# Earlier fallback-flag evaluation, and relaxed waits around the two layer boundaries of a raw Bass SAGE + MoE kernel

A Trainium2 kernel in raw Bass, reviewed for correctness before it was run.

## The reference

~~~python
import numpy as np
import jax
import jax.numpy as jnp
def _softmax(x, axis=-1):
    return jax.nn.softmax(x, axis=axis)
def _gelu(x):
    return jax.nn.gelu(x, approximate=True)
def _silu(x):
    return jax.nn.silu(x)
def _sigmoid(x):
    return jax.nn.sigmoid(x)
def _layernorm(x, axis=-1, eps=1e-05):
    m = jnp.mean(x, axis=axis, keepdims=True)
    v = jnp.var(x, axis=axis, keepdims=True)
    return (x - m) / jnp.sqrt(v + eps)
def _scatter_add(tgt, idx, src, axis=0):
    return tgt.at[idx].add(src)
def _segment_sum(src, seg, n):
    return jax.ops.segment_sum(src, seg, n)
kernel_name = 'mk_gnn_ffn_d1_gnn_r32_8581ef'
def setup_inputs(seed: int=0):
    np.random.seed(seed)
    _w = jnp.asarray
    def _rec_inputs():
        import jax
        import jax.numpy as jnp
        _gk = jax.random.key(seed)
        x = -0.0003713 + 1 * jax.random.normal(jax.random.fold_in(_gk, 1), (3125, 256), jnp.float32)
        src = jax.random.randint(jax.random.fold_in(_gk, 2), (50000,), 0, 3125, jnp.int32)
        dst = jax.random.randint(jax.random.fold_in(_gk, 3), (50000,), 0, 3125, jnp.int32)
        _o = jnp.argsort(dst, stable=True)
        src = src[_o]
        dst = dst[_o]
        return (x, src, dst)
    x, src, dst = _rec_inputs()
    def _L0_gnn_setup():
        import jax, jax.numpy as jnp
        import numpy as np
        N = 50000
        E = 12500
        D_IN = 256
        D_HID = 256
        D_OUT = 256
        def _sage_conv(x, edge_index, W_l, W_r, b):
            src, dst = (edge_index[0], edge_index[1])
            msgs = x[src]
            agg_sum = jax.ops.segment_sum(msgs, dst, num_segments=x.shape[0])
            deg = jax.ops.segment_sum(jnp.ones((edge_index.shape[1],), x.dtype), dst, num_segments=x.shape[0])
            agg = agg_sum / jnp.maximum(deg, 1.0)[:, None]
            return agg @ W_l + x @ W_r + b
        key = jax.random.key(seed)
        ks = jax.random.split(key, 8)
        x = jax.random.normal(ks[0], (N, D_IN), dtype=jnp.float32)
        edge_index = jax.random.randint(ks[1], (2, E), 0, N, dtype=jnp.int64)
        def glorot(k, fan_in, fan_out):
            lim = float(np.sqrt(6.0 / (fan_in + fan_out)))
            return jax.random.uniform(k, (fan_in, fan_out), jnp.float32, -lim, lim)
        return {'x': x, 'edge_index': edge_index, 'W1_l': glorot(ks[2], D_IN, D_HID), 'W1_r': glorot(ks[3], D_IN, D_HID), 'b1': jnp.zeros((D_HID,), jnp.float32), 'W2_l': glorot(ks[4], D_HID, D_OUT), 'W2_r': glorot(ks[5], D_HID, D_OUT), 'b2': jnp.zeros((D_OUT,), jnp.float32)}
    _L0_gnn_all = _L0_gnn_setup()
    _L0_gnn_in = {k: v for k, v in _L0_gnn_all.items() if k in ('W1_l', 'W1_r', 'b1', 'W2_l', 'W2_r', 'b2')}
    del _L0_gnn_all
    def _L0_ffn_setup():
        import jax, jax.numpy as jnp
        import numpy as np
        NUM_EXPERTS = 8
        TOP_K = 2
        B, S, D = (8, 256, 256)
        def _moe(tokens, router_w, w1, b1, w2, b2):
            N = tokens.shape[0]
            E = router_w.shape[0]
            logits = tokens.astype(jnp.float32) @ router_w.astype(jnp.float32).T
            probs = jax.nn.softmax(logits, axis=-1)
            rw, re = jax.lax.top_k(probs, TOP_K)
            if TOP_K > 1:
                rw = rw / jnp.maximum(rw.sum(-1, keepdims=True), 1e-12)
            rw = rw.astype(tokens.dtype)
            combine = jnp.zeros((N, E), tokens.dtype).at[jnp.arange(N)[:, None], re].set(rw)
            out = tokens
            for e in range(E):
                h = jax.nn.gelu(tokens @ w1[e] + b1[e], approximate=False)
                y = h @ w2[e] + b2[e]
                out = out + combine[:, e:e + 1] * y
            return out
        key = jax.random.key(seed)
        ks = jax.random.split(key, 4)
        scale = 1.0 / np.sqrt(D).astype(np.float32)
        return {'input_embeddings': jax.random.normal(ks[0], (B, S, D), jnp.float32), 'router_w': jax.random.normal(ks[1], (NUM_EXPERTS, D), jnp.float32) * scale, 'w1': jax.random.normal(ks[2], (NUM_EXPERTS, D, D), jnp.float32) * scale, 'b1': jnp.zeros((NUM_EXPERTS, D), jnp.float32), 'w2': jax.random.normal(ks[3], (NUM_EXPERTS, D, D), jnp.float32) * scale, 'b2': jnp.zeros((NUM_EXPERTS, D), jnp.float32)}
    _L0_ffn_all = _L0_ffn_setup()
    _L0_ffn_in = {k: v for k, v in _L0_ffn_all.items() if k in ('router_w', 'w1', 'b1', 'w2', 'b2')}
    del _L0_ffn_all
    return {'x': x, 'src': src, 'dst': dst, 'L0_gnn_W1_l': _L0_gnn_in['W1_l'], 'L0_gnn_W1_r': _L0_gnn_in['W1_r'], 'L0_gnn_b1': _L0_gnn_in['b1'], 'L0_gnn_W2_l': _L0_gnn_in['W2_l'], 'L0_gnn_W2_r': _L0_gnn_in['W2_r'], 'L0_gnn_b2': _L0_gnn_in['b2'], 'L0_ffn_router_w': _L0_ffn_in['router_w'], 'L0_ffn_w1': _L0_ffn_in['w1'], 'L0_ffn_b1': _L0_ffn_in['b1'], 'L0_ffn_w2': _L0_ffn_in['w2'], 'L0_ffn_b2': _L0_ffn_in['b2']}
def reference(x, src, dst, L0_gnn_W1_l, L0_gnn_W1_r, L0_gnn_b1, L0_gnn_W2_l, L0_gnn_W2_r, L0_gnn_b2, L0_ffn_router_w, L0_ffn_w1, L0_ffn_b1, L0_ffn_w2, L0_ffn_b2):
    import jax
    import jax.numpy as jnp
    def _L0_gnn_ref(x, edge_index, W1_l, W1_r, b1, W2_l, W2_r, b2):
        import jax, jax.numpy as jnp
        import numpy as np
        N = 50000
        E = 12500
        D_IN = 256
        D_HID = 256
        D_OUT = 256
        def _sage_conv(x, edge_index, W_l, W_r, b):
            src, dst = (edge_index[0], edge_index[1])
            msgs = x[src]
            agg_sum = jax.ops.segment_sum(msgs, dst, num_segments=x.shape[0])
            deg = jax.ops.segment_sum(jnp.ones((edge_index.shape[1],), x.dtype), dst, num_segments=x.shape[0])
            agg = agg_sum / jnp.maximum(deg, 1.0)[:, None]
            return agg @ W_l + x @ W_r + b
        h = _sage_conv(x, edge_index, W1_l, W1_r, b1)
        h = jax.nn.relu(h)
        out = _sage_conv(h, edge_index, W2_l, W2_r, b2)
        return out
    def _L0_ffn_ref(input_embeddings, router_w, w1, b1, w2, b2):
        import jax, jax.numpy as jnp
        import numpy as np
        NUM_EXPERTS = 8
        TOP_K = 2
        B, S, D = (8, 256, 256)
        def _moe(tokens, router_w, w1, b1, w2, b2):
            N = tokens.shape[0]
            E = router_w.shape[0]
            logits = tokens.astype(jnp.float32) @ router_w.astype(jnp.float32).T
            probs = jax.nn.softmax(logits, axis=-1)
            rw, re = jax.lax.top_k(probs, TOP_K)
            if TOP_K > 1:
                rw = rw / jnp.maximum(rw.sum(-1, keepdims=True), 1e-12)
            rw = rw.astype(tokens.dtype)
            combine = jnp.zeros((N, E), tokens.dtype).at[jnp.arange(N)[:, None], re].set(rw)
            out = tokens
            for e in range(E):
                h = jax.nn.gelu(tokens @ w1[e] + b1[e], approximate=False)
                y = h @ w2[e] + b2[e]
                out = out + combine[:, e:e + 1] * y
            return out
        b, s, d = input_embeddings.shape
        tokens = input_embeddings.reshape(b * s, d)
        return _moe(tokens, router_w, w1, b1, w2, b2).reshape(b, s, d)
    edge_index = jnp.stack([src, dst])
    x = x + _L0_gnn_ref(_layernorm(x, axis=-1), edge_index, L0_gnn_W1_l, L0_gnn_W1_r, L0_gnn_b1, L0_gnn_W2_l, L0_gnn_W2_r, L0_gnn_b2)
    x = x + _L0_ffn_ref(_layernorm(x, axis=-1)[None], L0_ffn_router_w, L0_ffn_w1, L0_ffn_b1, L0_ffn_w2, L0_ffn_b2)[0]
    return x
_drawn_inputs = setup_inputs
def setup_inputs(seed=0):
    import zlib
    import numpy as np
    out = dict(_drawn_inputs(seed))
    spreads = {'L0_gnn_b1': (0.0, 0.1),
     'L0_gnn_b2': (0.0, 0.1),
     'L0_ffn_b1': (0.0, 0.378),
     'L0_ffn_b2': (0.0, 0.1)}
    factors = {}
    for name, (base, spread) in spreads.items():
        noise = np.random.default_rng([zlib.crc32(name.encode()), seed]).standard_normal(out[name].shape)
        drawn = base * np.exp(spread * noise) if base else spread * noise
        out[name] = jnp.asarray(drawn.astype(out[name].dtype))
    for name, factor in factors.items():
        out[name] = (out[name] * factor).astype(out[name].dtype)
    return out
~~~

## The kernel before

This version passed the check below.

Parts that the change does not touch are left out, as marked.

~~~python
from contextlib import ExitStack
import concourse.bass as bass
from concourse import mybir
F32 = mybir.dt.float32
F16 = mybir.dt.float16
I32 = mybir.dt.int32
U32 = mybir.dt.uint32
ALU = mybir.AluOpType
ACT = mybir.ActivationFunctionType
AX = mybir.AxisListType
RMAX = bass.bass_isa.ReduceOp.max
P = 128
EPS = 1e-5
EXPONENT_AT = 23
def build(nc, x, src, dst, w1l, w1r, b1, w2l, w2r, b2, router_w, ew1, eb1, ew2, eb2, out):
    N, D = x.shape
    E = src.shape[0]
    KD = D // P
    NT = -(-N // P)
    LAST = N - (NT - 1) * P
    WD = 4
    KEYS = NT * WD
    GW = 8
    HALF = 4
    TILE_GROUPS = P // (GW * WD)
    NW = -(-N // (GW * WD)) * GW
    NGROUP = NW // GW
    WPP = 112
    NG = NW // WPP
    PARTS = ((0, 4), (4, NG))
    RUN = 125
    FIRSTS = 4
    CHUNK = FIRSTS * RUN
    NCH = E // CHUNK
    ALL_COLS = 400
    ALL_ROWS = E // ALL_COLS
    AC = NT * P
    NE = router_w.shape[0]
    TOPK = 2
    BATCH = 4
    AHEAD = BATCH - 1
    NB = (NT + AHEAD) // BATCH
    RING8 = 2 * BATCH
    REGION = N + P + (-(N + P)) % 16
    MAX_TILES = (TOPK * N) // P + NE
    MIN_TILES = (TOPK * N) // P
    YS_TILES = MAX_TILES + 1
    SPARE = YS_TILES - MIN_TILES
    MIN_PAIRS = (TOPK * N) // P // 2
    NTAB = MAX_TILES + 6
# ... lines 51 to 53 left out
    with ExitStack() as ctx:
        def sb(name, shape, dt):
            return ctx.enter_context(nc.sbuf_tensor(name, shape, dt))
        def sem(name):
            return ctx.enter_context(nc.semaphore(name))
        bank = [ctx.enter_context(nc.psum_tensor(f"bank{i}", [P, 512], F32)) for i in range(4, 8)]
        counts_ps = ctx.enter_context(nc.psum_tensor("counts_ps", [P, 4, 512], F32))
        z1_dram = nc.dram_tensor("z1_dram", (NT * P, D), F32, kind="Internal").ap()
        z2_dram = nc.dram_tensor("z2_dram", (NT * P, D), F32, kind="Internal").ap()
        y2_dram = nc.dram_tensor("y2_dram", (NT * P, 2 * D), F16, kind="Internal").ap()
        u_dram = nc.dram_tensor("u_dram", (NT * P, D), F32, kind="Internal").ap()
        xs_dram = nc.dram_tensor("xs_dram", (NE * REGION, D), F32, kind="Internal").ap()
        ys_dram = nc.dram_tensor("ys_dram", ((YS_TILES + SPARE) * P, D), F32, kind="Internal").ap()
# ... lines 67 to 102 left out
        STEP = 4
        STEPS = ALL_COLS // STEP
# ... lines 105 to 189 left out
        FREE_TILES = 2 * KD * D // P
# ... lines 191 to 242 left out
        RING = 3
# ... lines 244 to 256 left out
        S = {n: sem(n) for n in names}
        NQ = 5
# ... lines 259 to 282 left out
        def _(sp):
            sp.dma_start(dchunk, chunks).then_inc(S["edges_in"], 16)
            sp.dma_start(dnext[0:NCH - 1, 0:1], chunks[1:NCH, 0:1]).then_inc(S["edges_in"], 16)
            sp.dma_start(xt[:, :], x[0:P, :]).then_inc(S["x_in"], 16)
            for to, (l, r) in ((w, (w1l, w1r)), (w2_early, (w2l, w2r))):
                sp.dma_start(to[:, :, 0:D], l.rearrange("(k p) n -> p k n", p=P)).then_inc(S["w_in"], 16)
# ... lines 289 to 291 left out
            sp.wait_ge(S["normed"], 1)
            sp.dma_start(xt[:, :], x[P:2 * P, :]).then_inc(S["x_in"], 16)
            with sp.Fori(1, NT - 2) as t:
                sp.wait_ge(S["normed"], t + 1)
                sp.dma_start(xt[:, :], tile_rows(x, t + 1)).then_inc(S["x_in"], 16)
                sp.wait_ge(S["z1_in"], t)
                sp.dma_start(tile_rows(z1_dram, t - 1), zt[:, :]).then_inc(S["z_out"], 16)
            sp.wait_ge(S["pad_ok"], 1)
            sp.dma_start(xt[0:LAST, :], x[(NT - 1) * P:N, :]).then_inc(S["x_in"], 16)
            for t in range(NT - 3, NT):
                sp.wait_ge(S["z1_in"], t + 1)
                sp.dma_start(z1_dram[t * P:(t + 1) * P, :], zt[:, :]).then_inc(S["z_out"], 16)
            sp.wait_ge(S["flag_out"], 1)
            with sp.If(sp.value_load(flag_i[0:1, 0:1], min_val=0, max_val=1) == 1):
                sp.wait_ge(S["projected"], NT)
                sp.wait_ge(S["adj_in"], NGROUP)
                sp.dma_start(edge_i, dst.rearrange("(p c) -> p c", c=ALL_COLS)).then_inc(S["all_in"], 16)
                sp.wait_ge(S["all_free"], 1)
                sp.dma_start(edge_i, src.rearrange("(p c) -> p c", c=ALL_COLS)).then_inc(S["all_in"], 16)
                sp.wait_ge(S["all_done"], 1)
            sp.wait_ge(S["projected"], NT)
            sp.dma_start(w[:, :, 0:D], w2l.rearrange("(k p) n -> p k n", p=P)).then_inc(S["w_in"], 16)
            sp.dma_start(w[:, :, D:2 * D], w2r.rearrange("(k p) n -> p k n", p=P)).then_inc(S["w_in"], 16)
            sp.wait_ge(S["z_out"], 16 * NT)
            sp.dma_start(zi[:, :], z1_dram[0:P, :]).then_inc(S["z_in"], 16)
            with sp.Fori(0, NT - 1) as t:
                sp.wait_ge(S["h_in"], t + 1)
                sp.dma_start(zi[:, :], tile_rows(z1_dram, t + 1)).then_inc(S["z_in"], 16)
                sp.wait_ge(S["yz_in"], t + 1 + NT)
                sp.dma_start(tile_rows(z2_dram, t), zt[:, :]).then_inc(S["y2_out"], 16)
                sp.dma_start(tile_rows(y2_dram, t), yo[:, :]).then_inc(S["y2_out"], 16)
            y2v = y2_dram.rearrange("(t p) c -> p t c", p=P)
            def y2_chunk(c):
                sp.dma_start(y[:, NT // NQ * c:NT // NQ * (c + 1), 0:2 * D], y2v[:, NT // NQ * c:NT // NQ * (c + 1), :]
                             ).then_inc(y2_in[c], 16)
            sp.wait_ge(S["y2_out"], 32 * (NT - 1))
            sp.wait_ge(S["agg"], NT)
            for c in range(NQ - 1):
                y2_chunk(c)
            sp.wait_ge(S["h_in"], NT)
            sp.dma_start(zi[:, :], z2_dram[0:P, :]).then_inc(S["z_in"], 16)
            sp.dma_start(xt[:, :], x[0:P, :]).then_inc(S["x_in"], 16)
            sp.wait_ge(S["yz_in"], 2 * NT)
            sp.dma_start(z2_dram[(NT - 1) * P:, :], zt[:, :]).then_inc(S["y2_out"], 16)
            sp.dma_start(y2_dram[(NT - 1) * P:, :], yo[:, :]).then_inc(S["y2_out"], 16)
            sp.wait_ge(S["y2_out"], 32 * NT)
            y2_chunk(NQ - 1)
            for k in range(KD):
                sp.dma_start(rw_t[:, k, :], router_w[:, k * P:(k + 1) * P].rearrange("e p -> p e")
                             ).then_inc(S["rw_in"], 16)
            def node_tile(t):
                sp.wait_ge(S["zx_taken"], t + 1)
                sp.dma_start(zi[:, :], tile_rows(z2_dram, t + 1)).then_inc(S["z_in"], 16)
                sp.dma_start(xt[:, :], tile_rows(x, t + 1)).then_inc(S["x_in"], 16)
                sp.wait_ge(S["u_ready"], t + 1)
                sp.dma_start(tile_rows(u_dram, t), uo).then_inc(S["u_out"], 16)
            with sp.Fori(0, FREE_TILES) as t:
                node_tile(t)
            with sp.Fori(0, NE) as e:
                node_tile(e + FREE_TILES)
                sp.wait_ge(S["agg"], NT + FREE_TILES)
                for to, w_e in ((ew1_sb, ew1), (ew2_sb, ew2)):
                    sp.dma_start(to[:, bass.ds(e, 1), :].rearrange("p a (k n) -> p (a k) n", n=D),
                                 w_e[bass.ds(e, 1), :, :].rearrange("a (k p) n -> p (a k) n", p=P)
                                 ).then_inc(S["ew_in"], 16)
# ... lines 357 to 360 left out
            sp.wait_ge(S["zx_taken"], NT - 1)
            sp.dma_start(zi[:, :], z2_dram[(NT - 1) * P:, :]).then_inc(S["z_in"], 16)
            sp.dma_start(xt[0:LAST, :], x[(NT - 1) * P:N, :]).then_inc(S["x_in"], 16)
            for t in range(NT - 2, NT):
                sp.wait_ge(S["u_ready"], t + 1)
# ... lines 366 to 377 left out
            for q in range(2):
                sp.wait_ge(scattered[q], 16 * TOPK * len(range(q, NT, 2)))
            load_pair(0, first_rows)
            end = sp.value_load(ends_i[0:1, 0:1], min_val=MIN_TILES * P, max_val=YS_TILES * P)
# ... lines 382 to 406 left out
            for q in range(RING):
                sp.wait_ge(sum_out_of[q], 16 * len(range(q, NT, RING)))
        @block.gpsimd
        def _(pool):
            g = nc.gpsimd
            g.iota(wstart, [[WD, NW]], base=0, channel_multiplier=0).then_inc(S["iota"], 1)
            g.iota(wlo_i, [[WD * WPP, NG]], base=0, channel_multiplier=WD).then_inc(S["iota"], 1)
            g.iota(iota_4[:, :, :], [[1, P], [0, HALF]], base=1, channel_multiplier=0,
                   allow_small_or_imprecise_dtypes=True).then_inc(S["iota"], 1)
            pool.wait_ge(S["consts"], 1)
            g.affine_select(out=ident[:, :], in_=ident[:, :], compare_op=ALU.not_equal, fill=1.0, base=0,
                            pattern=[[-1, P]], channel_multiplier=1).then_inc(S["iota"], 1)
            pool.wait_ge(S["chunk_ix"], 1)
            for part, (lo, hi) in enumerate(PARTS):
                for k in range(lo, hi):
                    g.indirect_dma_start(crow[:, k, :], None, runs_of_dst,
                                         bass.IndirectOffsetOnAxis(ap=row_u[:, k:k + 1], axis=0)
                                         ).then_inc(chunk_in[part], 16)
            for part, (lo, hi) in enumerate(PARTS):
                pool.wait_ge(S["start_ix"], part + 1)
                for k in range(lo, hi):
                    for r, v in ((run_d, runs_dst), (run_s, runs_src)):
                        g.indirect_dma_start(r[:, k, :], None, v,
                                             bass.IndirectOffsetOnAxis(ap=start_u[:, k:k + 1], axis=1)
                                             ).then_inc(run_in[part], 16)
            with pool.Fori(0, NT) as t:
                pool.wait_ge(S["var_in"], t + 1)
                g.tensor_tensor(stat[:, 8:9], stat[:, 9:10], stat[:, 10:11], ALU.pow).then_inc(S["pool_step"], 1)
                pool.wait_ge(S["pool_step"], t + 1)
                g.tensor_tensor(stat[:, 13:14], stat[:, 8:9], stat[:, 12:13], ALU.mult).then_inc(S["rstd_in"], 1)
            pool.wait_ge(S["flag_in"], len(PARTS))
            g.partition_all_reduce(flag_all[:, :], flag[:, :], P, RMAX).then_inc(S["flag_all"], 1)
            pool.wait_ge(S["agg"], 1)
            g.iota(iota_ei, [[1, NE]], base=0, channel_multiplier=0).then_inc(S["iota"], 1)
            g.iota(iota_j, [[1, NTAB]], base=0, channel_multiplier=0).then_inc(S["iota"], 1)
            pool.wait_ge(S["tri_in"], 1)
            g.affine_select(out=node[:, NB * BATCH - 1:], in_=node[:, NB * BATCH - 1:], compare_op=ALU.is_ge, fill=0.0,
                            base=LAST - 1, pattern=[[0, 1]], channel_multiplier=-1).then_inc(S["iota"], 1)
            g.affine_select(out=tri, in_=tri, compare_op=ALU.is_gt, fill=0.0, base=0,
                            pattern=[[1, P]], channel_multiplier=-1).then_inc(S["iota"], 1)
            def root(t):
                pool.wait_ge(S["var_in"], t + NT + 1)
                g.tensor_tensor(stat[:, 8:9], stat[:, 9:10], stat[:, 10:11], ALU.pow).then_inc(S["rstd_in"], 1)
            def scatter(i, s, rows=P, first=False):
                pool.wait_ge(S["slots"], i * 2 + (s // BATCH + 1))
                pool.sem_inc(S["pool_held"], 1)
                for k in range(TOPK):
                    g.indirect_dma_start(xs_dram, bass.IndirectOffsetOnAxis(
                        ap=slot_u[s // BATCH][0:rows, s % BATCH * TOPK + k:s % BATCH * TOPK + k + 1], axis=0),
                        tok[(s + RING8 - AHEAD) % RING8][0:rows, :], None).then_inc(scattered[(s + 1) % 2], 16)
                if not first:
                    last = s % 2
                    pool.wait_ge(scattered[last], (i * BATCH + ((s - BATCH) // 2 + 1)) * (16 * TOPK))
                    pool.sem_inc(S["tok_free"], 1)
            def turn_of_tiles(i, first=False):
                for r in range(1, RING8 + 1):
                    root(i * RING8 + r)
                    for s in {1: (), RING8: (RING8 - 2, RING8 - 1)}.get(r, (r - 2,)):
                        if s >= AHEAD or not first:
                            scatter(i, s, first=first and s == AHEAD)
            pool.sem_inc(S["tok_free"], RING8)
            root(0)
            turn_of_tiles(0, True)
            with pool.Fori(1, (NT - 1) // RING8) as i:
                turn_of_tiles(i)
            for q in range(BATCH):
                scatter(NB // 2, q, LAST if q == BATCH - 1 else P)
            pool.wait_ge(S["table"], 1)
            pool.wait_ge(S["ys_padded"], 16)
            pairs = pool.value_load(npair_i[0:1, 0:1], min_val=MIN_PAIRS, max_val=(MAX_TILES + 1) // 2)
            with pool.Fori(0, pairs) as i:
                for h in range(2):
                    pool.wait_ge(S["ye_in"], i * 2 + h + 3)
                    pool.dma_start(ys_dram[bass.ds((i * 2 + h) * P, P), :], ye[h]).then_inc(ye_out[h], 16)
            for h in range(2):
                pool.wait_ge(ye_out[h], pairs * 16)
            def gather(t, s):
                pool.wait_ge(S["gix_in"], t + 1)
                pool.sem_inc(S["pool_held"], 1)
                for k in range(TOPK):
# ... lines 487 to 523 left out
        def _(dve):
# ... lines 525 to 568 left out
            v.tensor_reduce(scl[:, 3:4], bank[1][:, 0:D], AX.X, ALU.max)
            v.tensor_reduce(scl[:, 4:5], b1sq, AX.X, ALU.add).then_inc(S["wsum"], 1)
            dve.wait_ge(S["wroot"], 1)
            root = scl[:, 8:13]
# ... lines 573 to 583 left out
            for part, (lo, hi) in enumerate(PARTS):
# ... lines 585 to 596 left out
                v.scalar_tensor_tensor(flag[0:WPP, 2 + lo:2 + hi], rel[:, g_, RUN - 1:RUN].rearrange("p g a -> p (g a)"),
                                       float(WD), not_end[:, g_], ALU.is_lt, ALU.mult).then_inc(S["flag_in"], 1)
            for part, (lo, hi) in enumerate(PARTS):
                m, at = (hi - lo) * WPP, lo * WPP
                dve.wait_ge(S["keys_tr"], part + 1)
# ... lines 602 to 609 left out
            def stats(t):
                dve.wait_ge(S["x_in"], 16 * (t + 1))
                link(v.bn_stats(stat[:, 0:6], xt[:, :]))
                dve.sem_inc(S["held"], 1)
                link(v.bn_aggr(stat[:, 6:8], stat[:, 0:6]))
                v.tensor_scalar(stat[:, 12:13], stat[:, 6:7], -1.0, None, ALU.mult)
                v.tensor_scalar(stat[:, 9:10], stat[:, 7:8], EPS, None, ALU.add).then_inc(S["var_in"], 1)
            def split_y(t, out_, scale, bias=None):
                dve.wait_ge(S["hi_in"], t + 1)
                last = v.scalar_tensor_tensor(out_[0], bank[1][:, 0:D], scale, out_[1], ALU.mult, ALU.subtract)
                if bias is not None:
                    last = v.tensor_tensor(zt[:, :], bank[1][:, D:2 * D], bias, ALU.add)
                last.then_inc(S["yz_in"], 1)
            def yrow(t):
                return (y[:, bass.ds(t, 1), 0:D].rearrange("p a n -> p (a n)"),
                        y[:, bass.ds(t, 1), D:2 * D].rearrange("p a n -> p (a n)"))
            s1 = scl_i[:, 8:9].bitcast(F32)
            s2 = scl_i[:, 9:10].bitcast(F32)
            i1 = scl_i[:, 10:11].bitcast(F32)
            i2 = scl_i[:, 11:12].bitcast(F32)
            def phase1(t, first=False, groups=TILE_GROUPS):
                stats(t)
                for q in range(groups):
                    group = t * TILE_GROUPS + q
                    if first and q < 2:
                        group_onehots_now(group, q % 2)
                    else:
                        group_onehots(dve, group, q % 2)
                    if q == min(2, groups - 1) and not first:
                        split_y(t - 1, yrow(t - 1), s1)
            phase1(0, True)
            dve.wait_ge(S["deg_counted"], 1)
            v.memset(adj[:, :, NW * WD:AC], 0.0)
            phase1(1)
            per = 2
            with dve.Fori(2, NT - 1) as t:
                start = count[0]
                base[0] = (t - 2) * per
                phase1(t)
                assert count[0] - start == per
            base[0] = 0
            count[0] += per * (NT - 4)
            dve.wait_ge(S["nrm_tr"], NT - 1)
            link(v.memset(xt[:, :], 0.0))
            v.memset(stat[:, 11:12], 0.0).then_inc(S["pad_ok"], 1)
            phase1(NT - 1, groups=NGROUP - (NT - 1) * TILE_GROUPS)
            split_y(NT - 1, yrow(NT - 1), s1)
            dve.wait_ge(S["flag_all"], 1)
            link(v.tensor_reduce(flag_all[:, 15:16], flag_all[:, 0:2 + NG], AX.X, ALU.max))
            v.tensor_copy(flag_i[:, 0:1], flag_all[:, 15:16]).then_inc(S["flag_out"], 1)
            dve.wait_ge(S["flag_out"], 1)
            with dve.If(dve.value_load(flag_i[0:1, 0:1], min_val=0, max_val=1) == 1):
                n = [0]
                def then(ins, at=0):
                    n[0] += 1
                    ins.then_inc(S["all_keys"], 1)
                    dve.wait_ge(S["all_keys"], at + n[0])
                dve.wait_ge(S["projected"], NT)
                dve.wait_ge(S["z_out"], 16 * NT)
                dve.wait_ge(S["counted"], NGROUP)
                dve.wait_ge(S["all_in"], 16)
                then(v.memset(zero_h, 0.0))
                then(v.memset(window_at, 0.0))
                v.tensor_copy(edge_dst, edge_i).then_inc(S["all_free"], 1)
                dve.wait_ge(S["all_in"], 32)
                then(v.tensor_scalar(edge_rel.bitcast(I32), edge_i, P - 1, None, ALU.bitwise_and))
                then(v.tensor_scalar(edge_key.bitcast(I32), edge_i, P.bit_length() - 1, None, ALU.logical_shift_right))
                then(v.tensor_scalar(edge_lo, edge_rel.bitcast(I32), 1.0, None, ALU.add))
# ... lines 678 to 700 left out
            dve.wait_ge(S["deg_counted"], 1)
            link(v.tensor_scalar(rdeg1[:, :], bank[2][:, 0:NT], 1.0, None, ALU.max))
            link(v.reciprocal(rdeg[:, :], rdeg1[:, :]))
            link(v.tensor_scalar(rdeg1[:, :], rdeg[:, :], i1, None, ALU.mult))
            def phase2(t, s):
                dve.wait_ge(S["z_in"], 16 * (t + 1))
                link(v.tensor_tensor(zi[:, :], zi[:, :], b1b[:, :], ALU.add))
                dve.wait_ge(S["agg"], t + 1)
                d = rdeg1[:, bass.ds(t, 1)]
                link(v.scalar_tensor_tensor(zi[:, :], counts_ps[:, s, 0:D], d, zi[:, :], ALU.mult, ALU.add))
                dve.wait_ge(S["nrm_tr"], t + NT)
                v.scalar_tensor_tensor(nrm[:, :], counts_ps[:, s, D:2 * D], d, zi[:, :], ALU.mult, ALU.add
                                       ).then_inc(S["h_in"], 1)
            def phase2_split(t, first=False):
                if first:
                    dve.wait_ge(S["z_out"], 16 * NT)
                else:
                    dve.wait_ge(S["y2_out"], 32 * t)
                split_y(t + NT, (yo[:, 0:D], yo[:, D:2 * D]), s2, b2b[:, :])
            phase2(0, 0)
# ... lines 721 to 746 left out
            def x2_and_norm(t, s, k, alone=False):
                dve.wait_ge(S["z_in"], 16 * (t + 1 + NT))
                dve.wait_ge(S["x_in"], 16 * (t + 1 + NT))
                if not alone:
                    dve.wait_ge(S["u_ready"], t)
                v.tensor_tensor(zt[:, :], zi[:, :], xt[:, :], ALU.add).then_inc(S["zx_taken"], 1)
                dve.wait_ge(S["zx_taken"], t + 1)
                dve.wait_ge(S["agg"], t + 1 + NT)
                d = rdeg[:, bass.ds(t, 1)]
                link(v.scalar_tensor_tensor(zt[:, :], counts_ps[:, s, 0:D], d, zt[:, :], ALU.mult, ALU.add))
# ... lines 757 to 773 left out
            def choose(j):
# ... lines 775 to 779 left out
                for q in range(BATCH):
                    last = v.max(mx[:, q, :], lg[:, q, :])
                link(last)
                v.tensor_tensor(less, mx, mx[:, :, 0:1].to_broadcast((P, BATCH, NE)), ALU.subtract
# ... lines 784 to 798 left out
                dve.wait_ge(S["expd"], j + 1)
                link(v.tensor_reduce(esum, ex, AX.X, ALU.add))
                link(v.reciprocal(resum, esum))
                link(v.tensor_tensor(prob, ex[:, :, 0:TOPK], each(resum, TOPK), ALU.mult))
                link(v.tensor_reduce(esum, prob, AX.X, ALU.add))
                link(v.tensor_scalar(esum, esum, 1e-12, None, ALU.max))
                link(v.reciprocal(resum, esum))
                v.tensor_tensor(coef[:, bass.ds(j * BATCH, BATCH), :], prob, each(resum, TOPK), ALU.mult)
            def place(j, s):
                dve.wait_ge(S["prefix"], j + 1)
                link(v.tensor_tensor(pos, bank[3][:, 0:BATCH * NE].rearrange("p (t e) -> p t e", e=NE),
                                     base_e.rearrange("p (a e) -> p a e", a=1).to_broadcast((P, BATCH, NE)), ALU.add))
                v.tensor_tensor(base_e, base_e, bank[3][:, BATCH * NE:(BATCH + 1) * NE], ALU.add)
                for k in range(TOPK):
                    last = v.tensor_tensor(posm.rearrange("p (t k) e -> p t k e", k=TOPK)[:, :, k, :],
                                           mask.rearrange("p (t k) e -> p t k e", k=TOPK)[:, :, k, :], pos, ALU.mult)
                link(last)
                link(v.tensor_reduce(slot_f, posm, AX.X, ALU.add))
                v.tensor_copy(slots[:, bass.ds(j * BATCH * TOPK, BATCH * TOPK)], slot_f)
                v.tensor_copy(slot_u[s], slot_f).then_inc(S["slots"], 1)
            dve.wait_ge(S["y2_out"], 32 * NT)
            x2_and_norm(0, 0, 0, True)
            with dve.Fori(0, (NT - 1) // RING8) as i:
                start = count[0]
                base[0] = i * PER3
                for r in range(1, RING8 + 1):
                    x2_and_norm(i * RING8 + r, r % 2, r % RING8)
                    for half in range(2):
                        if r == half * BATCH + 1:
                            choose(i * 2 + half)
                        if r == half * BATCH + 2:
                            place(i * 2 + half, half)
                assert count[0] - start == PER3, count[0] - start
            base[0] = 0
            count[0] += PER3 * ((NT - 1) // RING8 - 1)
            choose(NB - 1)
            place(NB - 1, 0)
            dve.wait_ge(S["agg"], 2 * NT)
            v.memset(zero_t, 0.0).then_inc(S["zeros"], 1)
            v.tensor_copy(end_i, base_e).then_inc(S["ends"], 1)
# ... lines 839 to 852 left out
            link(v.tensor_tensor(past_all, jf.rearrange("p (a j) -> p a j", a=1).to_broadcast(shape),
                                 cum[3][:, 0:NE - 1].rearrange("p (e a) -> p e a", a=1).to_broadcast(shape), ALU.is_ge))
            v.tensor_reduce(tab_e, past_all.rearrange("p e j -> p j e"), AX.X, ALU.add)
            link(v.tensor_tensor(stay_all, past_all,
                                 jump[:, 0:NE - 1].rearrange("p (e a) -> p e a", a=1).to_broadcast(shape), ALU.mult))
            link(v.tensor_reduce(stay, stay_all.rearrange("p e j -> p j e"), AX.X, ALU.add))
            link(v.scalar_tensor_tensor(tab_r, jf, float(P), stay, ALU.mult, ALU.add))
            link(v.tensor_scalar(stay, jf, total, None, ALU.is_lt))
# ... lines 861 to 887 left out
            def hidden(i, es):
                for h in range(2):
                    dve.wait_ge(S["hid"], i * 2 + h + 1)
                    v.tensor_tensor(hb[h], counts_ps[:, 2 + h, 0:D], ew(eb_sb, es[h], 0), ALU.add
                                    ).then_inc(S["hb_in"], 1)
            def result(i, es, first=False):
                for h in range(2):
                    dve.wait_ge(S["ye_ps"], i * 2 + h + 1)
# ... lines 896 to 905 left out
            def indices(t, s):
                link(v.tensor_copy(gix[:, s, :], slots_y[:, bass.ds(t + AHEAD, 1), :].rearrange("p a k -> p (a k)")))
                v.memset(stat[:, 14:15], 0.0).then_inc(S["gix_in"], 1)
            def combine(t, s, turn, more=True, first=False):
                dve.wait_ge(yg_in[s], turn * (16 * TOPK) + 16 * TOPK)
                dve.wait_ge(ug_in[s], turn * 16 + 16)
# ... lines 912 to 938 left out
        def _(pe):
# ... lines 940 to 967 left out
            def transposes(t):
                for k in range(KD):
                    last = te.transpose(bank[0][:, k * P:(k + 1) * P], nrm[:, k * P:(k + 1) * P], ident[:, :])
                last.then_inc(S["nrm_tr"], 1)
            def project_half(t, k, first=False, layer1=False):
                if k == 0:
                    pe.wait_ge(S["nrm_t_in"], t + 1)
                    if not first:
                        pe.wait_ge(S["yz_in"], t)
                        if layer1:
                            pe.wait_ge(S["z1_in"], t)
                last = te.matmul(bank[1][:, :], nrm_t[:, k * P:(k + 1) * P], w[:, k, :],
                                 start=(k == 0), stop=(k == KD - 1))
                if k == KD - 1:
                    last.then_inc(S["projected"], 1)
            def project(t, layer1=False):
                for k in range(KD):
                    project_half(t, k, False, layer1)
            def counts(group, slot, fresh):
                if fresh:
                    pe.wait_ge(S["scaled"], 1)
                else:
                    pe.wait_ge(S["adj_in"], group - 1)
                group_counts(pe, group, slot)
            def phase1(t, first=False, groups=TILE_GROUPS):
                for q in range(groups):
                    counts(t * TILE_GROUPS + q, q % 2, first and q < 2)
                    if q == 1:
                        pe.wait_ge(S["normed"], t + 1)
                        if not first:
                            pe.wait_ge(S["nrm_t_in"], t)
                        transposes(t)
                    if q >= 2:
                        project_half(t, q - 2, first, True)
                if groups == 2:
                    project(t, True)
            phase1(0, True)
            with pe.Fori(1, NT - 1) as t:
                phase1(t)
            phase1(NT - 1, groups=NGROUP - (NT - 1) * TILE_GROUPS)
            def aggregate(t, s, mid=None, at=NT // 3, mid2=None, ready=None):
                for b in range(NT):
                    if ready is not None:
                        ready(b)
                    if mid is not None and b == at:
                        mid()
                    if mid2 is not None and b == NT - 2:
                        mid2()
                    last = te.matmul(counts_ps[:, s, :], adj[:, b, bass.ds(t * P, P)], y[:, b, :],
                                     start=(b == 0), stop=(b == NT - 1))
                last.then_inc(S["agg"], 1)
            def phase2(t, s, fresh=False, first=False):
                if not fresh:
                    pe.wait_ge(S["h_in"], t - 1)
                def mid():
                    pe.wait_ge(S["h_in"], t)
                    pe.wait_ge(S["nrm_t_in"], t + NT - 1)
                    transposes(t + NT - 1)
                aggregate(t, s, None if first else mid)
                if not first:
                    project(t + NT - 1)
            pe.wait_ge(S["flag_out"], 1)
            with pe.If(pe.value_load(flag_i[0:1, 0:1], min_val=0, max_val=1) == 1):
                pe.wait_ge(S["adj_in"], NGROUP)
                pe.sem_inc(S["all_counted"], 2)
                with pe.Fori(0, NW) as wi:
                    pe.wait_ge(S["all_kept"], wi + 1)
                    pe.wait_ge(S["all_onehot"], wi * STEPS + 1)
                    te.matmul(counts_ps[:, 0, 0:KEYS], zero_h, all_iota[:, 0:KEYS], start=True, stop=False)
                    with pe.Fori(0, STEPS // 2) as i:
                        for q in range(2):
                            pe.wait_ge(S["all_onehot"], wi * STEPS + i * 2 + (q + 1))
                            for c in range(STEP):
                                last = te.matmul(counts_ps[:, 0, 0:KEYS], all_src[:, q, c, :],
                                                 all_key[:, q, c, :], start=False, stop=False)
                            last.then_inc(S["all_counted"], 1)
                    te.matmul(counts_ps[:, 0, 0:KEYS], zero_h, all_iota[:, 0:KEYS], start=False, stop=True
                              ).then_inc(S["all_window"], 1)
                pe.wait_ge(S["all_kept"], NW + 1)
                with pe.Fori(0, NT) as t:
                    for b in range(NT):
                        last = te.matmul(bank[2][:, bass.ds(t, 1)], adj[:, b, bass.ds(t * P, P)], one_h[:, :],
                                         start=(b == 0), stop=(b == NT - 1))
                    last.then_inc(S["all_degrees"], 1)
            pe.wait_ge(S["w_in"], 128)
            pe.wait_ge(S["adj_in"], NGROUP)
            pe.wait_ge(S["yz_in"], NT)
            pe.wait_ge(S["z1_in"], NT)
            phase2(0, 0, True, True)
            phase2(1, 1, True)
            phase2(2, 0)
            with pe.Fori(1, NT // 2) as i:
                for q in range(2):
                    phase2(i * 2 + (q + 1), (q + 1) % 2)
            pe.wait_ge(S["h_in"], NT)
            pe.wait_ge(S["nrm_t_in"], 2 * NT - 1)
            transposes(2 * NT - 1)
            project(2 * NT - 1)
            def route(t, k, step, read=None):
                if step == 0:
                    pe.wait_ge(S["normed"], t + 1 + NT)
                    pe.wait_ge(S["nrm_t_in"], t + 2 * NT)
                    for c in range(KD):
                        last = te.transpose(bank[0][:, c * P:(c + 1) * P], tok[k][:, c * P:(c + 1) * P], ident[:, :])
                    last.then_inc(S["nrm_tr"], 1)
                if step == 1:
# ... lines 1074 to 1089 left out
            def first_reads(b):
                if b % (NT // NQ) == 0:
                    pe.wait_ge(y2_in[b // (NT // NQ)], 16)
            aggregate(0, 0, ready=first_reads)
            pe.wait_ge(S["rw_in"], 16 * KD)
            pe.wait_ge(S["iota"], 8)
            with pe.Fori(0, (NT - 1) // RING8) as i:
                for r in range(1, RING8 + 1):
                    pe.wait_ge(S["sums_free"], i * RING8 + r)
                    read = i * 2 + (r + 2) // BATCH
                    aggregate(i * RING8 + r, r % 2,
                              lambda: route(i * RING8 + (r - 1), r - 1, 0), NT - 7,
                              lambda: route(i * RING8 + (r - 1), r - 1, 1, read))
# ... lines 1103 to 1152 left out
        def _(act):
# ... lines 1154 to 1162 left out
            def high(t, to, scale):
                act.wait_ge(S["projected"], t + 1)
                a.activation(to, bank[1][:, 0:D], ACT.Copy, scale=scale).then_inc(S["hi_in"], 1)
            def phase1(t, first=False, groups=TILE_GROUPS):
                for q in range(groups):
                    if q == 0:
# ... lines 1169 to 1180 left out
                    if q == groups - 1:
                        act.wait_ge(S["projected"], t + 1)
                        if not first:
                            act.wait_ge(S["z_out"], 16 * t)
                        a.activation(zt[:, :], bank[1][:, D:2 * D], ACT.Copy).then_inc(S["z1_in"], 1)
                        high(t, y[:, bass.ds(t, 1), D:2 * D].rearrange("p a n -> p (a n)"),
                             scl_i[:, 8:9].bitcast(F32))
# ... lines 1188 to 1190 left out
            phase1(NT - 1, groups=NGROUP - (NT - 1) * TILE_GROUPS)
            act.wait_ge(S["flag_out"], 1)
            with act.If(act.value_load(flag_i[0:1, 0:1], min_val=0, max_val=1) == 1):
                act.sem_inc(S["all_kept"], 1)
# ... lines 1195 to 1200 left out
                act.sem_inc(S["all_done"], 1)
            def phase2(t, first=False):
                turn(t + NT, ACT.Relu)
                if not first:
                    act.wait_ge(S["y2_out"], 32 * t)
                high(t + NT, yo[:, D:2 * D], scl_i[:, 9:10].bitcast(F32))
            phase2(0, True)
# ... lines 1208 to 1246 left out
_INS = ["x", "src", "dst", "L0_gnn_W1_l", "L0_gnn_W1_r", "L0_gnn_b1", "L0_gnn_W2_l", "L0_gnn_W2_r", "L0_gnn_b2",
        "L0_ffn_router_w", "L0_ffn_w1", "L0_ffn_b1", "L0_ffn_w2", "L0_ffn_b2"]
def kernel(**inputs):
# ... lines 1250 to 1255 left out
    for name in _INS:
        a = _np.ascontiguousarray(inputs[name])
        arrays[f"in_{name}"] = a
        args.append(nc.dram_tensor(f"in_{name}", a.shape, _mybir.dt.from_np(a.dtype), kind="ExternalInput").ap())
    out = nc.dram_tensor("out_0", arrays["in_x"].shape, F32, kind="ExternalOutput").ap()
# ... lines 1261 to 1265 left out
~~~

## The change

The change takes the decision between the fast adjacency build and the all-edges fallback off the layer boundary. GpSimd reduces the flag before its per-tile loop, and Vector publishes `flag_out` after the first tile. Layer-1 aggregation on the TensorEngine starts on the 24 tiles already known to be ready and waits for the last one only at its own matmul. At the next boundary the reload of `y` becomes one sequence behind a single `y2_out` wait, and waits implied by others are dropped.

~~~diff
--- before.py
+++ after.py
@@ -319,24 +319,19 @@
                 sp.dma_start(zi[:, :], tile_rows(z1_dram, t + 1)).then_inc(S["z_in"], 16)
                 sp.wait_ge(S["yz_in"], t + 1 + NT)
                 sp.dma_start(tile_rows(z2_dram, t), zt[:, :]).then_inc(S["y2_out"], 16)
                 sp.dma_start(tile_rows(y2_dram, t), yo[:, :]).then_inc(S["y2_out"], 16)
-            y2v = y2_dram.rearrange("(t p) c -> p t c", p=P)
-            def y2_chunk(c):
-                sp.dma_start(y[:, NT // NQ * c:NT // NQ * (c + 1), 0:2 * D], y2v[:, NT // NQ * c:NT // NQ * (c + 1), :]
-                             ).then_inc(y2_in[c], 16)
-            sp.wait_ge(S["y2_out"], 32 * (NT - 1))
-            sp.wait_ge(S["agg"], NT)
-            for c in range(NQ - 1):
-                y2_chunk(c)
-            sp.wait_ge(S["h_in"], NT)
-            sp.dma_start(zi[:, :], z2_dram[0:P, :]).then_inc(S["z_in"], 16)
-            sp.dma_start(xt[:, :], x[0:P, :]).then_inc(S["x_in"], 16)
             sp.wait_ge(S["yz_in"], 2 * NT)
             sp.dma_start(z2_dram[(NT - 1) * P:, :], zt[:, :]).then_inc(S["y2_out"], 16)
             sp.dma_start(y2_dram[(NT - 1) * P:, :], yo[:, :]).then_inc(S["y2_out"], 16)
             sp.wait_ge(S["y2_out"], 32 * NT)
-            y2_chunk(NQ - 1)
+            y2v = y2_dram.rearrange("(t p) c -> p t c", p=P)
+            for c in range(NQ):
+                sp.dma_start(y[:, NT // NQ * c:NT // NQ * (c + 1), 0:2 * D], y2v[:, NT // NQ * c:NT // NQ * (c + 1), :]
+                             ).then_inc(y2_in[c], 16)
+                if c == 0:
+                    sp.dma_start(zi[:, :], z2_dram[0:P, :]).then_inc(S["z_in"], 16)
+                    sp.dma_start(xt[:, :], x[0:P, :]).then_inc(S["x_in"], 16)
             for k in range(KD):
                 sp.dma_start(rw_t[:, k, :], router_w[:, k * P:(k + 1) * P].rearrange("e p -> p e")
                              ).then_inc(S["rw_in"], 16)
             def node_tile(t):
@@ -428,15 +423,15 @@
                     for r, v in ((run_d, runs_dst), (run_s, runs_src)):
                         g.indirect_dma_start(r[:, k, :], None, v,
                                              bass.IndirectOffsetOnAxis(ap=start_u[:, k:k + 1], axis=1)
                                              ).then_inc(run_in[part], 16)
+            pool.wait_ge(S["flag_in"], len(PARTS))
+            g.partition_all_reduce(flag_all[:, :], flag[:, :], P, RMAX).then_inc(S["flag_all"], 1)
             with pool.Fori(0, NT) as t:
                 pool.wait_ge(S["var_in"], t + 1)
                 g.tensor_tensor(stat[:, 8:9], stat[:, 9:10], stat[:, 10:11], ALU.pow).then_inc(S["pool_step"], 1)
                 pool.wait_ge(S["pool_step"], t + 1)
                 g.tensor_tensor(stat[:, 13:14], stat[:, 8:9], stat[:, 12:13], ALU.mult).then_inc(S["rstd_in"], 1)
-            pool.wait_ge(S["flag_in"], len(PARTS))
-            g.partition_all_reduce(flag_all[:, :], flag[:, :], P, RMAX).then_inc(S["flag_all"], 1)
             pool.wait_ge(S["agg"], 1)
             g.iota(iota_ei, [[1, NE]], base=0, channel_multiplier=0).then_inc(S["iota"], 1)
             g.iota(iota_j, [[1, NTAB]], base=0, channel_multiplier=0).then_inc(S["iota"], 1)
             pool.wait_ge(S["tri_in"], 1)
@@ -639,8 +634,11 @@
                         split_y(t - 1, yrow(t - 1), s1)
             phase1(0, True)
             dve.wait_ge(S["deg_counted"], 1)
             v.memset(adj[:, :, NW * WD:AC], 0.0)
+            dve.wait_ge(S["flag_all"], 1)
+            link(v.tensor_reduce(flag_all[:, 15:16], flag_all[:, 0:2 + NG], AX.X, ALU.max))
+            v.tensor_copy(flag_i[:, 0:1], flag_all[:, 15:16]).then_inc(S["flag_out"], 1)
             phase1(1)
             per = 2
             with dve.Fori(2, NT - 1) as t:
                 start = count[0]
@@ -653,11 +651,8 @@
             link(v.memset(xt[:, :], 0.0))
             v.memset(stat[:, 11:12], 0.0).then_inc(S["pad_ok"], 1)
             phase1(NT - 1, groups=NGROUP - (NT - 1) * TILE_GROUPS)
             split_y(NT - 1, yrow(NT - 1), s1)
-            dve.wait_ge(S["flag_all"], 1)
-            link(v.tensor_reduce(flag_all[:, 15:16], flag_all[:, 0:2 + NG], AX.X, ALU.max))
-            v.tensor_copy(flag_i[:, 0:1], flag_all[:, 15:16]).then_inc(S["flag_out"], 1)
             dve.wait_ge(S["flag_out"], 1)
             with dve.If(dve.value_load(flag_i[0:1, 0:1], min_val=0, max_val=1) == 1):
                 n = [0]
                 def then(ins, at=0):
@@ -815,9 +810,8 @@
                 link(last)
                 link(v.tensor_reduce(slot_f, posm, AX.X, ALU.add))
                 v.tensor_copy(slots[:, bass.ds(j * BATCH * TOPK, BATCH * TOPK)], slot_f)
                 v.tensor_copy(slot_u[s], slot_f).then_inc(S["slots"], 1)
-            dve.wait_ge(S["y2_out"], 32 * NT)
             x2_and_norm(0, 0, 0, True)
             with dve.Fori(0, (NT - 1) // RING8) as i:
                 start = count[0]
                 base[0] = i * PER3
@@ -1015,16 +1009,20 @@
                         mid2()
                     last = te.matmul(counts_ps[:, s, :], adj[:, b, bass.ds(t * P, P)], y[:, b, :],
                                      start=(b == 0), stop=(b == NT - 1))
                 last.then_inc(S["agg"], 1)
+            def last_tile_in(b):
+                if b == NT - 1:
+                    pe.wait_ge(S["yz_in"], NT)
+                    pe.wait_ge(S["z1_in"], NT)
             def phase2(t, s, fresh=False, first=False):
                 if not fresh:
                     pe.wait_ge(S["h_in"], t - 1)
                 def mid():
                     pe.wait_ge(S["h_in"], t)
                     pe.wait_ge(S["nrm_t_in"], t + NT - 1)
                     transposes(t + NT - 1)
-                aggregate(t, s, None if first else mid)
+                aggregate(t, s, None if first else mid, ready=last_tile_in if fresh and first else None)
                 if not first:
                     project(t + NT - 1)
             pe.wait_ge(S["flag_out"], 1)
             with pe.If(pe.value_load(flag_i[0:1, 0:1], min_val=0, max_val=1) == 1):
@@ -1050,10 +1048,8 @@
                                          start=(b == 0), stop=(b == NT - 1))
                     last.then_inc(S["all_degrees"], 1)
             pe.wait_ge(S["w_in"], 128)
             pe.wait_ge(S["adj_in"], NGROUP)
-            pe.wait_ge(S["yz_in"], NT)
-            pe.wait_ge(S["z1_in"], NT)
             phase2(0, 0, True, True)
             phase2(1, 1, True)
             phase2(2, 0)
             with pe.Fori(1, NT // 2) as i:
~~~

## The check

The check is the build for the chip, then a run in the instruction-level simulator with its race detector on. The run must end, and the outputs must be finite and agree with the reference within bounds. The ways it can end:

A. it passes
B. a data race: two accesses to the same memory (SBUF, PSUM or DRAM) that nothing orders, a PSUM bank conflict among them
C. a semaphore race: a wait that different increments can meet, or an increment or clear that is not ordered with a wait and can change what the wait sees
D. deadlock or hang: instructions wait on each other for ever, whether the build finds the cycle, the simulator stops, or the run times out
E. NaN or inf turns up in an output or on the way
F. wrong values: finite, but they differ from the reference by more than the check allows
G. a read of memory that was never written or still holds another tile's data, or an access out of bounds
H. the build refuses the kernel: no space, an operand or instruction that the hardware rules do not allow, or a check of the builder such as low-precision accumulation
I. the chip stops the program with an error

## The review, before the run

Numbers used: NT = 25, NGROUP = 98, two groups in the last tile, NQ = 5, five tiles per chunk.

**Early `flag_out`, the largest risk.** It used to follow `split_y(NT - 1, ...)`, so SP, PE and ACT inherited "Vector has finished phase 1" from it. That is gone, so each engine needs its own ordering.
- PE: `aggregate(0, ...)` reads `y[:, b, :]`. The last `project(t, True)` has t = 24 and runs `pe.wait_ge(S["yz_in"], t)`, which covers tiles 0..23. `split_y` first waits on `hi_in`, so ACT's half of each tile is covered too. Tile 24 is covered by `last_tile_in` at b = 24.
- Bank 1: ACT's read for `z1_in` must end before `project(NT)` overwrites the bank. `z1_in` >= 25 is still awaited inside `phase2(0)`, before that project.
- `counts_ps` slot 0: `pe.wait_ge(S["adj_in"], NGROUP)` stays ahead of the aggregation. The late phase-1 readers of PSUM use bank 1, a different bank.
- SP: `w` is reloaded after `projected` >= 25. `zi` is loaded after `z_out` >= 16*25, hence after `z1_in` 25 and after the last counts matmuls. The only phase-1 Vector work possibly still running there is the last `split_y`, on `y` and bank 1.
- ACT: its first layer-2 writes follow `nrm_tr` and `projected` beyond 25, which PE issues only after the waits above.
- GpSimd: `agg` >= 1 still implies `yz_in` 25, because the wait precedes the matmul that carries the increment.

**Flag reduction moved ahead of the Pool loop.** `flag_in` reaches 2 in Vector's loop over `PARTS`, before `phase1(0, True)`. That loop consumes gathers which Pool has already issued, and Pool's visible code supplies nothing else to it. Vector's wait on `flag_all` sits after tile 0, whose `rstd_in` Pool produces just after the reduction. No cycle.

**Link counter.** One `link` moves ahead of the Fori. The body still has two links (`bn_stats`, `bn_aggr`), so `per = 2` holds. The trips are 2..23, that is 22, and `per * (NT - 4)` adds the other 21. The absolute count stays consistent.

**Second boundary on SP.** The explicit `agg` >= 25 and `h_in` >= 25 waits are gone. `yz_in` >= 50 implies them by semaphores: Vector waits for `agg` 25 before `h_in` 25. PE waits for `h_in` 25 before the last transposes. Then follow `nrm_tr`, `nrm_t_in`, `projected` 50, `hi_in` 50 and `yz_in` 50. So all readers of `y` and `zi` are done when the chunks and the new `zi` arrive. `y2_out` >= 800 covers both stores of all 25 tiles. Each chunk has its own `y2_in[c]`, matching `first_reads`.

**Removed Vector wait on `y2_out`.** `x2_and_norm(0)` overwrites `zt`, which the last `z2_dram` store reads. Its `z_in` wait is 16*26. That increment belongs to the `zi` load, which SP issues after `y2_out` >= 800. Ordered through SP. `x_in` also reaches 16*26.

**Deadlock at the tail.** SP now waits for `yz_in` 50 directly. That needs `z_in` 400, issued in the SP loop at t = 23, and `y2_out` 768, from that loop's stores. Neither depends on the chunks.

**Numerics and shapes.** The arithmetic, operands, dtypes and accumulation order are unchanged. Sorted random edges average 64 per four-node window against a run of 125, so the fallback should stay untaken.

**Least trust.** The allocations of `flag` and `flag_all`, and the writers of flag columns 0 and 1, are not shown. If `flag_all` shared bytes with early phase-1 scratch, or those columns were written after `flag_in`, the earlier reduction would race. The unchanged wait on `flag_in` suggests both columns are complete by then.

A 0.87, B 0.06, C 0.01, D 0.02, E 0.005, F 0.015, G 0.01, H 0.005, I 0.005

Forecast: A.

## The result

The version passed the check.

## Which parts matter

Each of these was run through the same check:

- the change without its part at lines 323 to 333 (from `y2v = y2_dram.rearrange("(t p) c -> p t c", p=P)`) of the kernel before: failed with a data race ("RaceCondition: Single-core race (core 0) / WRITE(zt) without proper synchronization with prior op READ(zt) that updates y2_out to 784, but this WRITE only waited on y2_out >= 768. The prior op is SDMA packets on HWDGE queue of SP (qSPDynamicHW) engines 0,1,2,3,4,5,6,7,8,9,10,11,12,13,14,15 (#139 on engine 0). / Prior Instruction I-165 :  SP DMACopy wait:S[yz_in]>=50 out=[dt.float32@z2_dram_set+786432:[[256, 128], [1, 256]]] in=[dt.float32@zt_set:[[256, 128], [1, 256]]] queue=qSPDynamicHW mode=Copy oob_is_err=True cce_op=AluOpType.bypass single_packet=Fal")
- the change without its part at lines 437 to 643 (from `pool.wait_ge(S["flag_in"], len(PARTS))`) of the kernel before: deadlocked ("DeadlockException: Deadlock detected! / simulate(): machine quiescent with 9 timeline(s) still parked — deadlock: /   core 0 I-100: parked on SemWait { wait: SyncWait { sync_type: semaphore, id: 153, ant_name: Some("flag_out"), wait_mode: sem_ge_imm, wait_value: Some(1), wait_reg: None }, receive_overhead_ns: 0 }")

## Why

The passing run and the two leave-out runs fix the main points. The remaining places rest on reading the code.

**`zt` at the second boundary (decided by a run).** The last `z2_dram` store reads `zt`. `x2_and_norm(0, 0, 0, True)` then writes `zt`, and Vector's own `dve.wait_ge(S["y2_out"], 32 * NT)` is gone. Vector's highest remaining wait on that semaphore comes from `phase2_split`, at t = 24: 32 * 24 = 768.

What holds now is SP's order: both tile-24 stores, then `sp.wait_ge(S["y2_out"], 32 * NT)` (800), then chunk 0, then the new `zi` load. Vector waits `16 * (t + 1 + NT)` = 416 on `z_in` before it writes. Only that load, the 26th on `z_in`, can bring it to 416, so the stores have finished.

With SP's old lines 323 to 333 kept, a 26th `zi` load comes before the store and `z_in` at 416 proves nothing about it. That run failed with a data race: the read of `zt` takes `y2_out` to 784, while the write "only waited on y2_out >= 768". Dropping Vector's wait therefore depends on SP no longer loading `zi` early.

**The flag (one part decided by a run).** By the printed line numbers, the second leave-out restores Pool's reduction after the loop and drops Vector's early block before `phase1(1)`. Vector's late block stays deleted, so no increment of `flag_out` remains. Every engine that reaches `wait_ge(S["flag_out"], 1)` parks there, Vector itself included, and the tool reports such a park.

Pool's move is needed by reading, not run. Suppose only Pool kept its old order. Vector would stand at `dve.wait_ge(S["flag_all"], 1)`, which precedes `phase1(1)`. Pool would stand at trip t = 1 of its loop, waiting for `var_in` >= 2, and its reduction would come after that loop. That `var_in` comes from `stats(1)` inside `phase1(1)`, so the two would wait for each other.

**`y` at the second boundary (not run separately).** SP dropped `agg` >= 25 and `h_in` >= 25. `yz_in` >= 50 implies both:
- `split_y(49)` waits for `hi_in` 50, which follows `projected` 50.
- PE reaches `project(2 * NT - 1)` only after `pe.wait_ge(S["h_in"], NT)`.
- Vector's 25th `h_in` follows `agg` 25.

So the layer-1 aggregation has finished reading `y`, and Vector has finished reading `zi`, before either is reloaded.

**`y` at the first boundary (not run separately).** `project` for tile 24 waited for `yz_in` >= 24, so tiles 0 to 23 of `y` are ready. `last_tile_in` waits for 25 at b = 24, just before tile 24 is read. The same place waits for `z1_in` 25, before layer 2's first projection reuses `bank[1]`. Dropping the `yz_in` wait there would let PE read tile 24 before Vector had written it.

**Counts.** The moved `link` stands outside the `Fori`, so `per = 2` and the assert still hold.

**Not settled.** The runs do not say which side of the flag branch was taken. With `flag_out` early, SP, PE and ACT no longer inherit "phase 1 is over on Vector" from it, and the fallback branch relies on its own waits, partly left out. How much time the change saves is not shown.

## On a chip

The DMA page says a completion semaphore at its full count means the data has landed, and the `z_in` / `y2_out` chain rests on exactly that. The PSUM page says two engines in one bank and quadrant at once raise an error, so the `bank[1]` hand-over at the first boundary depends on `yz_in` and `z1_in` on a chip too. No chip run is shown, and the fallback side of the branch may not have been exercised in the simulator either.

## The review in hindsight

The forecast of A was right. The step that a run tests most directly was "That increment belongs to the `zi` load, which SP issues after `y2_out` >= 800. Ordered through SP." The first leave-out supports it: with SP's early `zi` load back, a write of `zt`, by reading the same Vector write, races at 784 against 768.

On the flag, the review found no cycle, correctly. It did not say that Vector's move depends on Pool's.

The weaker step is the fallback: "so the fallback should stay untaken" rests on an average of 64 edges per window. That is a likely guess about the input. It does not trace the branch under an early `flag_out`, and no run settles it. The place it trusted least, the bytes of `flag` and `flag_all`, gave no trouble in the passing run.

## What to carry to other kernels

When a wait is deleted because another wait implies it, find the exact increment that carries the implication and check that its instruction is ordered after the event's completion, as by a wait issued before it. Here `z_in` stood in for `y2_out` because the load had moved behind SP's wait for the stores to complete. When a producer block moves earlier on one engine, check whether the blocks that feed it on the other engines must move as well, and check that the increments that others wait for are all still there. Compare numbers, such as 768 against 784, as well as the program order on each engine.
